# A change to a kernel

A Trainium2 kernel in raw Bass. Each change is traced through the code before it is run; then its result is given, and at the end why.

## The inputs

The reference program's inputs, by name, type and shape:

~~~text
x: float32 [2, 128, 256]
ctx_2048: float32 [2, 2048, 256]
L0_attn_Wq: float32 [256, 256]
L0_attn_Wk: float32 [256, 256]
L0_attn_Wv: float32 [256, 256]
L0_attn_Wo: float32 [256, 256]
L0_attn_gamma: float32 [16]
L0_attn_beta: float32 [16]
L0_ffn_router_w: float32 [256, 16]
L0_ffn_router_b: float32 [16]
L0_ffn_expert_w: float32 [256, 256]
L0_ffn_expert_b: float32 [256]
L1_xattn_q_w: float32 [256, 2048]
L1_xattn_q_b: float32 [2048]
L1_xattn_k_w: float32 [256, 2048]
L1_xattn_k_b: float32 [2048]
L1_xattn_v_w: float32 [256, 2048]
L1_xattn_v_b: float32 [2048]
L1_xattn_ki_w: float32 [256, 2048]
L1_xattn_ki_b: float32 [2048]
L1_xattn_vi_w: float32 [256, 2048]
L1_xattn_vi_b: float32 [2048]
L1_xattn_o_w: float32 [2048, 256]
L1_xattn_o_b: float32 [256]
L1_xattn_nq_s: float32 [2048]
L1_xattn_nkt_s: float32 [2048]
L1_xattn_nki_s: float32 [2048]
L1_attn_Wq: float32 [256, 256]
L1_attn_bq: float32 [256]
L1_attn_Wk: float32 [256, 256]
L1_attn_bk: float32 [256]
L1_attn_Wv: float32 [256, 256]
L1_attn_bv: float32 [256]
L1_attn_Wo: float32 [256, 256]
L1_attn_bo: float32 [256]
L1_ffn_w_gate_up: float32 [2048, 256]
L1_ffn_w_proj: float32 [256, 1024]
~~~

## The kernel

This version passes the check below. Parts that the changes do not touch are left out, as marked.

~~~python
from collections import namedtuple
from contextlib import ExitStack
import concourse.bass as bass
from concourse import mybir
ALU = mybir.AluOpType
ACT = mybir.ActivationFunctionType
F32 = mybir.dt.float32
F32R = mybir.dt.float32r
BF16 = mybir.dt.bfloat16
U32 = mybir.dt.uint32
X_AXIS = mybir.AxisListType.X
P = 128
# ... lines 13 to 17 left out
HEADS = 16
HD = D // HEADS
HPC = P // HD
INNER = HEADS * P
BANK = 512
# ... lines 23 to 38 left out
def perceiver_kernel(nc, a, out, last_stage="F"):
    ctx = ExitStack()
    with ctx:
# ... lines 42 to 55 left out
        quarter = sb("quarter", [P, HPC])
        ones = sb("ones", [P, P])
        lo_row = sb("lo_row", [3, 1])
        junk = sb("junk", [P, BANK])
# ... lines 60 to 67 left out
        sum_all = sb("sum_all", [P, 2, 1], F32, keys)
        inv_sum = sb("inv_sum", [P, 2, 2], F32, keys)
# ... lines 70 to 109 left out
        q_diag = sb("q_diag", [P, 2, HPC, P], F32, early)
        attn = sb("attn", [P, 2, HPC, P], F32, early)
# ... lines 112 to 199 left out
        signals = """x_in ctx_in0 ctx_in1 vec_in bw_in cw_in const_ready dve_step tp_zero
# ... lines 201 to 203 left out
            qpad_hi_ready qpad_ready scores_ready masked part_max max_ready sum_ready probs_ready pt_psum pt_hi pt_lo pv_done pv_copied ctx_cleared c_pair_hi c_pair_ready sel_ready fin_psum inv_ready x_upd
# ... lines 205 to 218 left out
        def _(sp):
# ... lines 220 to 255 left out
            if "D" in stages:
                sp.wait_ge(s.x_upd, B * HEADS)
# ... lines 258 to 303 left out
        def _(pool):
# ... lines 305 to 324 left out
            done(nc.gpsimd.affine_select(out=quarter[:], in_=quarter[:], compare_op=ALU.is_ge, fill=0.0, base=0,
                                         pattern=[[-HD, HPC]], channel_multiplier=1))
# ... lines 327 to 329 left out
            done(nc.gpsimd.affine_select(out=quarter[:], in_=quarter[:], compare_op=ALU.is_ge, fill=0.0, base=HD - 1,
                                         pattern=[[HD, HPC]], channel_multiplier=-1))
# ... lines 332 to 401 left out
        def _(pe):
# ... lines 403 to 474 left out
                for ic in range(DC):
                    for oc in range(DC):
                        m = nc.tensor.transpose(tp[:, j % 2, ic * D + oc * P:ic * D + (oc + 1) * P],
                                                w4[:, j, oc, ic * P:(ic + 1) * P], ident[:])
                m.then_inc(s.w4T_psum, 1)
            for b in range(B):
                pe.wait_ge(s.kt_hi, (b + 1) * DC * len(KT_GROUPS))
                pe.wait_ge(s.kt_lo, (b + 1) * DC * len(KT_GROUPS))
                pe.wait_ge(s.g_read, 4)
                def key_norms():
                    for t, (first, rows) in enumerate(TILES):
                        k = b * NT + t
                        w = W_IMG if t in IMG_TILES else W_TXT
                        if k >= 4:
                            pe.wait_ge(s.z_read, k - 3)
                        o = z_banks[k % 4][0:rows, 0:D + 2]
                        for c in range(DC):
                            m = split_mm(o, kT_hi[:, c, first:first + rows], kT_lo[:, c, first:first + rows],
                                         g_hi[:, w, c, :], g_lo[:, w, c, :], start=c == 0, stop=c == DC - 1)
                        m.then_inc(s.z_psum, 1)
                    pe.wait_ge(s.z_read, (b + 1) * NT)
                def a_scores(u, k, j, first=False):
                    if j == 0:
                        pe.wait_ge(s.qpad_ready, u + 1)
                    if j % 2 == 0 and not first:
                        pe.wait_ge(s.probs_ready, 2 * u - 1 + j // 2)
                    cols = slice(j * BANK, (j + 1) * BANK)
                    m = split_mm(ps[:, cols], qpad_hi[:, k, :], qpad_lo[:, k, :],
                                 kT_hi[:, k, cols], kT_lo[:, k, cols], start=True, stop=True)
                    if j:
                        m.then_inc(s.scores_ready, 1)
                def a_turn(u, step, first):
                    if step == 0 and not first:
                        pe.wait_ge(s.pt_lo, NG * u - 1)
                    if step == 2 and not first:
                        pe.wait_ge(s.pt_lo, NG * u)
                    if step == 3:
                        pe.wait_ge(s.pt_lo, NG * u + 1)
                    if step == 4:
                        pe.wait_ge(s.pt_lo, NG * u + 3)
                    g = TURN_ORDER[step]
                    for j, t in enumerate(PT_GROUPS[g]):
                        first_key, rows = TILES[t]
                        o = mp[0:rows, 0:P] if g == 4 else tp[0:rows, g % 2, j * P:(j + 1) * P]
                        m = nc.tensor.transpose(o, probs[:, first_key:first_key + rows], ident[:])
                    m.then_inc(s.pt_psum, 1)
                def a_weigh(i, steps):
                    u = HEADS * b + 2 * i + 1
                    for step in steps:
                        pe.wait_ge(s.pt_lo, NG * u + step + 1)
                        if step == 0:
                            pe.wait_ge(s.c_pair_ready, HPC * b + i + 1)
                        for t in PT_GROUPS[TURN_ORDER[step]]:
                            rows = TILES[t][1]
                            for part in (aT_p_hi, aT_p_lo):
                                m = mm(op[0:4 * HD, 0:2 * P], c_pair[0:rows, t, :], part[0:rows, t, :, :],
                                       start=t == 0 and part is aT_p_hi, stop=step == NG - 1 and t == 15 and part is aT_p_lo)
                        if step == NG - 1:
                            m.then_inc(s.pv_done, 1)
                def a_finish(i):
                    pe.wait_ge(s.pv_copied, HPC * b + i + 1)
                    for k in range(2):
                        m = mm(op[:, 2 * P + k * HD:2 * P + (k + 1) * HD], a_out[:, k, :], sel[:, k, :],
                               start=True, stop=True)
                    m.then_inc(s.fin_psum, 1)
                def a_body(i, first=False, last=False):
                    for k in range(2):
                        u = HEADS * b + 2 * i + k
                        nxt = not (last and k == 1)
                        fresh = first and k == 0 and b == 0
                        if nxt:
                            a_scores(u + 1, 1 - k, 2)
                            a_scores(u + 1, 1 - k, 3)
                        pe.wait_ge(s.probs_ready, 2 * u + 2)
                        a_turn(u, 0, fresh)
                        a_turn(u, 1, fresh)
# ... lines 551 to 560 stand in the diff
                    turn = last and b + 1 < B
                    if turn:
                        pe.wait_ge(s.ctx_in1, 64)
                    if not first:
                        pe.wait_ge(s.x_upd, HEADS * b + 2 * i)
                    elif b > 0:
                        pe.wait_ge(s.x_upd, HEADS * b)
                    for step in range(NG if last else 3):
                        if turn:
                            build_kT(b + 1, b + 1, range(2 * step, 2 * step + 2))
                        a_weigh(i, (step,))
                    if last:
                        a_finish(i)
                if b == 0:
                    pe.wait_ge(s.w4T_ready, 4)
                for j in range(4):
                    a_scores(HEADS * b, 0, j, first=b == 0)
                pe.wait_ge(s.hT_ready, 1)
                pe.wait_ge(s.x_upd, HEADS * b) if b else None
                key_norms()
                a_scores(HEADS * b + 1, 1, 0)
                a_scores(HEADS * b + 1, 1, 1)
                a_body(0, first=True)
                with pe.Fori(1, HPC - 1) as i:
                    a_body(i)
                a_body(HPC - 1, last=True)
            if "B" in stages:
                ln_transposes(1)
                pe.wait_ge(s.hT_ready, 2)
                pe.wait_ge(s.w4T_ready, 4)
                for b in range(B):
                    for j, o in enumerate((ps[:, b * BANK:b * BANK + D], ps[:, b * BANK + D:(b + 1) * BANK],
                                           ps[:, (2 + b) * BANK:(2 + b) * BANK + D])):
                        for c in range(DC):
                            m = mm(o, hT[:, c, b * P:(b + 1) * P], w4T[:, j, c, :], start=c == 0, stop=c == DC - 1)
                    m.then_inc(s.b_q_psum, 1)
                pe.wait_ge(s.b_norm, 1)
                for b in range(B):
                    for j in range(2):
                        for c in range(DC):
                            m = nc.tensor.transpose(tp[:, b, (j * DC + c) * P:(j * DC + c + 1) * P],
                                                    qk[:, b, j, c * P:(c + 1) * P], ident[:])
                m.then_inc(s.b_psum_ready, 1)
                pe.wait_ge(s.b_T_ready, 1)
                pe.wait_ge(s.b_v_ready, 1)
                for n in range(B * DC):
                    pe.wait_ge(s.b_diag, n + 1)
                    if n >= 2:
                        pe.wait_ge(s.b_sq, n - 1)
                    for j in range(2):
                        at = (n % 2) * 2 * BANK + j * BANK
                        m = mm(ps[:, at:at + BANK], kTs[:, n // DC, n % DC, :], q_diag[:, n % 2, 4 * j:4 * j + 4, :],
                               start=True, stop=True)
                    m.then_inc(s.b_s_psum, 1)
                for b in range(B):
                    pe.wait_ge(s.b_attn, DC * (b + 1))
                    for h in range(HEADS):
                        m = mm(tp[:, b, h * (HD + 1):(h + 1) * (HD + 1)], attn_m[:, b, h, :], v_one[:, b, h, :],
                               start=True, stop=True)
                    m.then_inc(s.b_o_psum, 1)
                pe.wait_ge(s.b_o_ready, 1)
                for c in range(DC):
                    for b in range(B):
                        m = nc.tensor.transpose(mp[:, c * D + b * P:c * D + (b + 1) * P], o_b[:, b, c * P:(c + 1) * P],
                                                ident[:])
                m.then_inc(s.b_psum_ready, 1)
                pe.wait_ge(s.b_oT_ready, 1)
                for b in range(B):
                    for c in range(DC):
                        m = mm(op[:, b * D:(b + 1) * D], oT_b[:, c, b * P:(b + 1) * P], w4T[:, 3, c, :],
                               start=c == 0, stop=c == DC - 1)
                m.then_inc(s.b_psum_ready, 1)
            if "C" in stages:
                ln_transposes(2)
                pe.wait_ge(s.hT_ready, 3)
                pe.wait_ge(s.cw_in, 64)
# ... lines 637 to 929 left out
                               start=c == 0, stop=c == DC - 1)
                m.then_inc(s.e_psum_ready, 1)
            if "F" in stages:
                ln_transposes(5)
                pe.wait_ge(s.f_h_ready, 1)
                pe.wait_ge(s.f_wT_ready, 6)
                def gate_up(n):
                    b, half = n // 2, n % 2
                    if n >= 2:
                        pe.wait_ge(s.f_act, n - 1)
                    for kind in range(2):
                        o = ps[:, (2 * half + kind) * BANK:(2 * half + kind + 1) * BANK]
                        for c in range(DC):
                            rhs = wgT[:, c, kind * FFN + half * BANK:kind * FFN + (half + 1) * BANK]
                            mm(o, hT_hi[:, c, b * P:(b + 1) * P], rhs, start=c == 0, stop=False)
                            m = mm(o, hT_lo[:, c, b * P:(b + 1) * P], rhs, start=False, stop=c == DC - 1)
                    m.then_inc(s.f_gu_psum, 1)
                def turn_act(n):
                    pe.wait_ge(s.f_act, n + 1)
                    if n >= 2:
                        pe.wait_ge(s.f_aT_lo, n - 1)
                    for j in range(4):
                        m = nc.tensor.transpose(tp[:, n % 2, j * P:(j + 1) * P], h_act[:, n % 2, j * P:(j + 1) * P],
                                                ident[:])
                    m.then_inc(s.f_aT_psum, 1)
                def project(n):
                    b, half = n // 2, n % 2
                    pe.wait_ge(s.f_aT_hi, n + 1)
                    pe.wait_ge(s.f_aT_lo, n + 1)
                    for c in range(4):
                        o, rhs = op[:, b * D:(b + 1) * D], wpT[:, 4 * half + c, :]
                        mm(o, aT_hi[:, n % 2, c, :], rhs, start=half == 0 and c == 0, stop=False)
                        m = mm(o, aT_lo[:, n % 2, c, :], rhs, start=False, stop=half == 1 and c == 3)
                    m.then_inc(s.f_y_psum, 1)
                gate_up(0)
                gate_up(1)
                for n in range(2 * B):
                    turn_act(n)
                    if n + 2 < 2 * B:
                        gate_up(n + 2)
                    project(n)
        @block.scalar
        def _(act):
            sc = nc.scalar
            n_kt = [0]
            def ln_sqrt(n):
                act.wait_ge(s.ln_var, n + 1)
                sc.activation(ln_std[:], ln_var[:], ACT.Sqrt).then_inc(s.ln_std, 1)
            ln_sqrt(0)
            def build_kT(n):
                for c in range(DC):
                    for g, (col, tiles) in enumerate(KT_GROUPS):
                        k = (n * DC + c) * len(KT_GROUPS) + g
                        wide, at = sum(TILES[t][1] for t in tiles), (k % 4) * BANK
                        act.wait_ge(s.kt_psum, k + 1)
                        sc.activation(kT_hi[:, c, col:col + wide], ps[:, at:at + wide], ACT.Copy).then_inc(s.kt_hi, 1)
            build_kT(0)
            def gram(i, slot, first):
                h = 2 * i + slot
                act.wait_ge(s.gwT_psum, h + 1)
                if not first:
                    act.wait_ge(s.g_acc, h - 1)
                sc.activation(gwT_hi[:, slot, :, 0:D], tp[:, slot, :].rearrange("p (w n) -> p w n", w=2),
                              ACT.Copy).then_inc(s.gwT_hi, 1)
            for slot in range(2):
                gram(0, slot, True)
            with act.Fori(1, HEADS // 2) as i:
                for slot in range(2):
                    gram(i, slot, False)
            for j in range(4):
                act.wait_ge(s.w4T_psum, j + 1)
                sc.activation(w4T[:, j, :, :].rearrange("p c n -> p (c n)"), tp[:, j % 2, :], ACT.Copy
                              ).then_inc(s.w4T_ready, 1)
            for b in range(B):
                def a_exp(u, k, halves, first=False):
# ... lines 1005 to 1011 stand in the diff
                        cols = slice(half * KEYS // 2, (half + 1) * KEYS // 2)
                        sc.activation(probs[:, cols], ps[:, cols], ACT.Exp, bias=neg_max[:, k, 0:1],
                                      accum_out=row_sum[:, k, half:half + 1]).then_inc(s.probs_ready, 1)
                def pair_hi(i, first):
                    if not first:
                        act.wait_ge(s.pv_done, HPC * b + i)
                    sc.activation(c_pair[:, :, 0:2 * HD].rearrange("p t (k d) -> p t k d", k=2),
                                  ctx_t[:, b, :, :].rearrange("p t (k n) -> p t k n", k=2)[:, :, :, bass.ds(i * HD, HD)],
                                  ACT.Copy).then_inc(s.c_pair_hi, 1)
                def a_copy_pt(u, k, step):
                    g = TURN_ORDER[step]
                    rows, n = (1, 1) if g == 4 else (P, 4)
                    act.wait_ge(s.pt_psum, NG * u + step + 1)
                    src = mp[0:1, 0:P] if g == 4 else tp[:, g % 2, :]
                    sc.activation(aT_p_hi[0:rows, 4 * g:4 * g + n, k, :], src.rearrange("p (t n) -> p t n", n=P),
                                  ACT.Copy).then_inc(s.pt_hi, 1)
                def copy_sums(i):
                    act.wait_ge(s.pv_done, HPC * b + i + 1)
                    sc.activation(a_out[:].rearrange("p k n -> p (k n)"), op[0:4 * HD, 0:2 * P],
                                  ACT.Copy).then_inc(s.pv_copied, 1)
                def a_body(i, first=False, last=False):
                    for k in range(2):
                        u = HEADS * b + 2 * i + k
                        nxt = not (last and k == 1)
                        for step in range(3):
                            a_copy_pt(u, k, step)
                        if nxt:
                            a_exp(u + 1, 1 - k, (0,))
                        for step in range(3, NG):
                            a_copy_pt(u, k, step)
                        if k == 0 and not first:
                            copy_sums(i - 1)
                        if nxt:
                            a_exp(u + 1, 1 - k, (1,))
                        if k == 0 and not first:
                            pair_hi(i, False)
                a_exp(HEADS * b, 0, range(2), first=b == 0)
                pair_hi(0, b == 0)
                a_body(0, first=True)
                with act.Fori(1, HPC - 1) as i:
                    a_body(i)
                a_body(HPC - 1, last=True)
                if b + 1 < B:
                    build_kT(b + 1)
                copy_sums(HPC - 1)
            if "B" in stages:
                ln_sqrt(1)
                act.wait_ge(s.b_var, 1)
                sc.activation(qk_std[:], qk_var[:], ACT.Sqrt).then_inc(s.b_std, 1)
                for n in range(DC * B):
                    act.wait_ge(s.b_s_psum, n + 1)
                    if n >= 2:
                        act.wait_ge(s.b_attn, n - 1)
                    at = (n % 2) * 2 * BANK
                    sc.activation(attn[:, n % 2, :, :], ps[:, at:at + 2 * BANK].rearrange("p (h n) -> p h n", n=P),
                                  ACT.Square).then_inc(s.b_sq, 1)
            if "C" in stages:
                ln_sqrt(2)
                act.wait_ge(s.c_max, 1)
                for b in range(B):
                    sc.activation(r_exp[:, b, :], logits[:, b, :], ACT.Exp, bias=r_max[:, b:b + 1],
                                  accum_out=r_sum[:, b:b + 1]).then_inc(s.c_exp, 1)
            if "D" in stages:
                ln_sqrt(3)
                act.wait_ge(s.kms_ready, 1)
                sc.activation(k_std[:], k_ms[:], ACT.Sqrt).then_inc(s.kstd_ready, 1)
                def split_context(b):
                    for rows, tiles in KEY_PARTS:
                        i = sc.activation(c_hi[rows, tiles, :], ctx_t[rows, b, tiles, :], ACT.Copy)
                    i.then_inc(s.c_hi_ready, 1)
                def fold_hi(g, slot):
                    act.wait_ge(s.f_psum, g + 1)
                    sc.activation(f_hi[:, slot, :, :, :].rearrange("p w c n -> p (w c n)"), mp[:],
                                  ACT.Copy).then_inc(s.f_hi_ready, 1)
                split_context(0)
# ... lines 1087 to 1118 left out
                        rows, n = (1, 1) if g == 4 else (P, 4)
                        act.wait_ge(s.d_pt_psum, NG * (HEADS * b + h) + k + 1)
                        sc.activation(pT_hi[0:rows, 4 * g:4 * g + n, :],
                                      tp[0:rows, (slot + k) % 2, 0:n * P].rearrange("p (t n) -> p t n", n=P),
                                      ACT.Copy).then_inc(s.d_pt_hi, 1)
                    def copy_out(h):
                        act.wait_ge(s.d_oT_psum, HEADS * b + h + 1)
                        sc.activation(oT_s[:].rearrange("p w c n -> p (w c n)"), mp[:], ACT.Copy).then_inc(s.d_oT_ready, 1)
                    def body(h, slot, prev=True, nxt=True, nxt2=True):
                        copy_pt(h, slot, 0)
                        if prev:
                            copy_out(h - 1)
                        for k in range(1, NG):
                            copy_pt(h, slot, k)
                        if nxt2:
                            fold_hi(HEADS * b + h + 2, slot)
                        if nxt:
                            d_exp(h + 1, 1 - slot)
                    if b > 0:
                        act.wait_ge(s.d_pv, 2 * HEADS * b)
                        split_context(b)
                    d_exp(0, 0)
                    body(0, 0, prev=False)
                    body(1, 1)
                    with act.Fori(1, HEADS // 2 - 1) as i:
                        body(2 * i, 0)
                        body(2 * i + 1, 1)
                    body(HEADS - 2, 0, nxt2=b + 1 < B)
                    body(HEADS - 1, 1, nxt=False, nxt2=b + 1 < B)
                    if b + 1 < B:
                        build_kT(3 + b)
                        copy_r(b + 1)
                    copy_out(HEADS - 1)
            if "E" in stages:
                ln_sqrt(4)
                tp16 = tp[:].rearrange("p s n -> p (s n)").bitcast(BF16)
                for g in range(6):
                    if g == 2:
                        act.wait_ge(s.e_min_ready, 1)
                        sc.activation(e_exp[:].rearrange("p j b d -> p (j b d)"),
                                      e_min[:].rearrange("p j b d -> p (j b d)"), ACT.Exp).then_inc(s.e_exp_ready, 1)
                    act.wait_ge(s.f_wT_psum, g + 1)
                    src = tp16[:, (g % 2) * 2 * BANK:(g % 2 + 1) * 2 * BANK]
                    if g < 4:
                        dst, src = wgT[:, :, g * BANK:(g + 1) * BANK], src.rearrange("p (c n) -> p c n", c=DC)
                    else:
                        dst, src = wpT[:, :, (g - 4) * P:(g - 3) * P], src.rearrange("p (c n) -> p c n", n=P)
                    sc.activation(dst, src, ACT.Copy).then_inc(s.f_wT_ready, 1)
            if "F" in stages:
                ln_sqrt(5)
                def sigmoid(n):
                    act.wait_ge(s.f_gu_psum, n + 1)
                    if n >= 2:
                        act.wait_ge(s.f_used, n - 1)
                    sc.activation(s_sig[:, n % 2, :], ps[:, n % 2 * 2 * BANK:(n % 2 * 2 + 1) * BANK],
                                  ACT.Sigmoid).then_inc(s.f_sig, 1)
                sigmoid(0)
                sigmoid(1)
                for n in range(2 * B):
                    act.wait_ge(s.f_aT_psum, n + 1)
                    if n >= 2:
                        act.wait_ge(s.f_y_psum, n - 1)
                    sc.activation(aT_hi[:, n % 2, :, :].rearrange("p c n -> p (c n)"), tp[:, n % 2, :],
                                  ACT.Copy).then_inc(s.f_aT_hi, 1)
                    if n + 2 < 2 * B:
                        sigmoid(n + 2)
                act.wait_ge(s.f_sq, 1)
                sc.activation(h_std[:], h_ss[:], ACT.Sqrt).then_inc(s.f_std, 1)
        @block.vector
        def _(dve):
            v = nc.vector
            steps = [0]
            def step(ins):
                steps[0] += 1
                ins.then_inc(s.dve_step, 1)
# ... lines 1194 to 1200 stand in the diff
                for b in range(B):
                    step(v.bn_stats(ln_stats[:, b, :], x[:, b, :]))
                    step(v.bn_aggr(ln_mv[:, b, :], ln_stats[:, b, :]))
                v.tensor_scalar(ln_var[:], ln_mv[:, :, 1], 1e-5, None, ALU.add).then_inc(s.ln_var, 1)
            def ln_second(n):
                dve.wait_ge(s.ln_std, n + 1)
                step(v.reciprocal(ln_rstd[:], ln_std[:]))
                for b in range(B):
                    i = v.tensor_scalar(hn[:, b, :], x[:, b, :], ln_mv[:, b, 0:1], ln_rstd[:, b:b + 1],
                                        ALU.subtract, ALU.mult)
                i.then_inc(s.ln_done, 1)
            def ln_third(n):
                dve.wait_ge(s.lnT_psum, n + 1)
                step(v.tensor_copy(hT[:].rearrange("p c n -> p (c n)"), mp[:]))
            def layer_norm(n):
                ln_first(n)
                ln_second(n)
                dve.wait_ge(s.lnT_psum, n + 1)
                v.tensor_copy(hT[:].rearrange("p c n -> p (c n)"), mp[:]).then_inc(s.hT_ready, 1)
                dve.wait_ge(s.hT_ready, n + 1)
            dve.wait_ge(s.vecT_psum, 1)
            step(v.tensor_copy(vec[:].rearrange("p v h -> p (v h)"), mp[:, 0:P]))
            Q_B, K_B, KI_B, V_B, VI_B, NQ, NKT, NKI = range(8)
            step(v.tensor_tensor(qk_s[:, W_TXT, :], vec[:, NQ, :], vec[:, NKT, :], ALU.mult))
            step(v.tensor_tensor(qk_s[:, W_IMG, :], vec[:, NQ, :], vec[:, NKI, :], ALU.mult))
            step(v.tensor_tensor(vb_sum[:], vec[:, V_B, :], vec[:, VI_B, :], ALU.add))
            for w in range(2):
                i = v.tensor_tensor_reduce(junk[:, w * HEADS:(w + 1) * HEADS], vec[:, K_B + w, :], vec[:, K_B + w, :],
                                           1.0, 0.0, ALU.mult, ALU.add, kb_sq[:, w:w + 1])
                i.then_inc(s.kbsq_in, 1)
            dve.wait_ge(s.x_in, 16)
            ln_first(0)
            ln_second(0)
            def build_kT(n):
                for c in range(DC):
                    for g, (col, tiles) in enumerate(KT_GROUPS):
                        k = (n * DC + c) * len(KT_GROUPS) + g
                        wide, at = sum(TILES[t][1] for t in tiles), (k % 4) * BANK
                        dve.wait_ge(s.kt_hi, k + 1)
                        v.tensor_tensor(kT_lo[:, c, col:col + wide], ps[:, at:at + wide],
                                        kT_hi[:, c, col:col + wide].bitcast(F32), ALU.subtract).then_inc(s.kt_lo, 1)
            build_kT(0)
            def gram(i, slot, first):
                h = 2 * i + slot
                if not first:
                    dve.wait_ge(s.g_acc, h - 1)
                v.tensor_copy(gwT_hi[:, slot, :, D:D + 1], vec[:, K_B:K_B + 2, bass.ds(h, 1)]
                              ).then_inc(s.gw_bias, 1)
                dve.wait_ge(s.gw_bias, h + 1)
                dve.wait_ge(s.gwT_hi, h + 1)
                v.tensor_tensor(gwT_lo[:, slot, :, 0:D], tp[:, slot, :].rearrange("p (w n) -> p w n", w=2),
                                gwT_hi[:, slot, :, 0:D].bitcast(F32), ALU.subtract)
                v.tensor_tensor(gwT_lo[:, slot, :, D:D + 1], vec[:, K_B:K_B + 2, bass.ds(h, 1)],
                                gwT_hi[:, slot, :, D:D + 1].bitcast(F32), ALU.subtract).then_inc(s.gwT_lo, 1)
            for slot in range(2):
                gram(0, slot, True)
            with dve.Fori(1, HEADS // 2) as i:
                for slot in range(2):
                    gram(i, slot, False)
            dve.wait_ge(s.g_acc, HEADS)
            for w in range(2):
                for c in range(DC):
                    o = ps[:, (w * DC + c) * BANK:(w * DC + c) * BANK + D + 2]
                    step(v.tensor_copy(g_hi[:, w, c, :], o))
                    v.tensor_tensor(g_lo[:, w, c, :], o, g_hi[:, w, c, :].bitcast(F32), ALU.subtract).then_inc(s.g_read, 1)
            dve.wait_ge(s.kbsq_psum, 1)
            step(v.tensor_copy(kb_sq_all[:], op[:, 0:2]))
            dve.wait_ge(s.lnT_psum, 1)
            v.tensor_copy(hT[:].rearrange("p c n -> p (c n)"), mp[:]).then_inc(s.hT_ready, 1)
            dve.wait_ge(s.hT_ready, 1)
            for b in range(B):
                def key_norms():
                    for t, (first, rows) in enumerate(TILES):
                        k = b * NT + t
                        z = z_banks[k % 4][0:rows, 0:D + 2]
                        dve.wait_ge(s.z_psum, k + 1)
                        step(v.tensor_tensor_reduce(junk[0:rows, 0:D], z[:, 0:D], ctx_t[0:rows, b, t, :], 1.0, 0.0,
                                                    ALU.mult, ALU.add, k_ms[0:rows, b, t:t + 1]))
                        v.scalar_tensor_tensor(k_ms[0:rows, b, t:t + 1], z[:, D:D + 1], 2.0, k_ms[0:rows, b, t:t + 1],
                                               ALU.mult, ALU.add).then_inc(s.z_read, 1)
                def a_qpad(u, k, hh):
                    src = hT[:, k, b * P:(b + 1) * P]
                    v.tensor_scalar(qpad_f[:, k, :], src, quarter[:, bass.ds(hh, 1)], None, ALU.mult)
                    v.tensor_scalar(qpad_hi[:, k, :], src, quarter[:, bass.ds(hh, 1)], None,
                                    ALU.mult).then_inc(s.qpad_hi_ready, 1)
                    dve.wait_ge(s.qpad_hi_ready, u + 1)
                    v.tensor_tensor(qpad_lo[:, k, :], qpad_f[:, k, :], qpad_hi[:, k, :].bitcast(F32),
                                    ALU.subtract).then_inc(s.qpad_ready, 1)
                def a_max(u, k, part):
                    dve.wait_ge(s.scores_ready, 3 * u + part + 1)
                    if part == 2:
                        v.memset(junk[:, 0:1], 0.0)
                        v.copy_predicated(ps[:, KEYS - P:KEYS], future[:].bitcast(U32), fill[:]).then_inc(s.masked, 1)
                        dve.wait_ge(s.masked, u + 1)
                    cols = (slice(0, 2 * BANK), slice(2 * BANK, 3 * BANK), slice(3 * BANK, KEYS))[part]
                    v.tensor_reduce(part_max[:, k, part:part + 1], ps[:, cols], X_AXIS, ALU.max
                                    ).then_inc(s.part_max, 1)
                    if part == 2:
                        dve.wait_ge(s.part_max, 3 * u + 3)
                        v.tensor_reduce(neg_max[:, k, 0:1], part_max[:, k, :], X_AXIS, ALU.max,
                                        negate=True).then_inc(s.max_ready, 1)
                def pair_lo(i):
                    dve.wait_ge(s.c_pair_hi, HPC * b + i + 1)
                    v.tensor_tensor(c_pair[:, :, 2 * HD:4 * HD].rearrange("p t (k d) -> p t k d", k=2),
                                    ctx_t[:, b, :, :].rearrange("p t (k n) -> p t k n", k=2)[:, :, :, bass.ds(i * HD, HD)],
                                    c_pair[:, :, 0:2 * HD].rearrange("p t (k d) -> p t k d", k=2).bitcast(F32),
                                    ALU.subtract).then_inc(s.c_pair_ready, 1)
                def a_copy_pt(u, k, step):
                    g = TURN_ORDER[step]
                    rows, n = (1, 1) if g == 4 else (P, 4)
                    dve.wait_ge(s.pt_hi, NG * u + step + 1)
                    src = mp[0:1, 0:P] if g == 4 else tp[:, g % 2, :]
                    v.tensor_tensor(aT_p_lo[0:rows, 4 * g:4 * g + n, k, :], src.rearrange("p (t n) -> p t n", n=P),
                                    aT_p_hi[0:rows, 4 * g:4 * g + n, k, :].bitcast(F32), ALU.subtract
                                    ).then_inc(s.pt_lo, 1)
                def add_pair(i):
                    dve.wait_ge(s.fin_psum, HPC * b + i + 1)
                    for k in range(2):
                        dst = x[:, b, bass.ds(k * P + i * HD, HD)]
                        v.scalar_tensor_tensor(dst, op[:, 2 * P + k * HD:2 * P + (k + 1) * HD], inv_sum[:, k, 0:1], dst,
                                               ALU.mult, ALU.add).then_inc(s.x_upd, 1)
                def a_body(i, first=False, last=False):
                    for k in range(2):
                        u = HEADS * b + 2 * i + k
                        nxt = not (last and k == 1)
                        if not last:
                            a_qpad(u + 2, k, i + 1)
                        if nxt:
                            a_max(u + 1, 1 - k, 1)
                            a_max(u + 1, 1 - k, 2)
                        for step in range(NG):
# ... lines 1332 to 1347 stand in the diff
                    a_qpad(HEADS * b + k, k, 0)
                for part in range(3):
                    a_max(HEADS * b, 0, part)
                key_norms()
                if b == 0:
                    v.tensor_tensor(sel[:].rearrange("p k d -> p (k d)"), ident[0:4 * HD, 0:2 * HD],
                                    ident[0:4 * HD, 2 * HD:4 * HD], ALU.add).then_inc(s.sel_ready, 1)
                pair_lo(0)
                a_max(HEADS * b + 1, 1, 0)
                a_body(0, first=True)
# ... lines 1358 to 1364 stand in the diff
                step(v.memset(v_one[:], 1.0))
                layer_norm(1)
                heads = B * 2 * HEADS
                def by_head(t):
                    return t[:].rearrange("p b j (h d) -> p (b j h) d", d=HD)
                def over_width(t):
                    return t[:].unsqueeze(2).to_broadcast([P, heads, HD])
                def over_heads(t):
                    return t[:].unsqueeze(1).to_broadcast([P, heads, HD])
                dve.wait_ge(s.bw_in, 16 * 6)
                dve.wait_ge(s.b_q_psum, 2)
                step(v.tensor_tensor(by_head(qk2), ps[:, 0:2 * BANK].rearrange("p (g d) -> p g d", d=HD),
                                     over_heads(gamma), ALU.mult))
                for b in range(B):
                    i = v.tensor_copy(v_one[:, b, :, 0:HD],
                                      ps[:, (2 + b) * BANK:(2 + b) * BANK + D].rearrange("p (h d) -> p h d", d=HD))
                i.then_inc(s.b_v_ready, 1)
                step(v.tensor_tensor(by_head(qk), by_head(qk2), over_heads(beta), ALU.add))
                step(v.tensor_reduce(qk_mean[:], by_head(qk), X_AXIS, ALU.add))
                step(v.tensor_scalar(qk_mean[:], qk_mean[:], 1.0 / HD, None, ALU.mult))
                step(v.tensor_tensor(by_head(qk2), by_head(qk), over_width(qk_mean), ALU.subtract))
                step(v.tensor_tensor(by_head(qk), by_head(qk2), by_head(qk2), ALU.mult))
                step(v.tensor_reduce(qk_var[:], by_head(qk), X_AXIS, ALU.add))
                v.tensor_scalar(qk_var[:], qk_var[:], 1.0 / HD, 1e-5, ALU.mult, ALU.add).then_inc(s.b_var, 1)
                dve.wait_ge(s.b_std, 1)
                step(v.reciprocal(qk_mean[:], qk_std[:]))
                v.tensor_tensor(by_head(qk), by_head(qk2), over_width(qk_mean), ALU.mult).then_inc(s.b_norm, 1)
                dve.wait_ge(s.b_psum_ready, 1)
                step(v.tensor_copy(qT[:].rearrange("p b c n -> p b (c n)"), tp[:, :, 0:D]))
                v.tensor_copy(kTs[:].rearrange("p b c n -> p b (c n)"), tp[:, :, D:2 * D]).then_inc(s.b_T_ready, 1)
                def diagonal(n):
                    if n >= 2:
                        dve.wait_ge(s.b_s_psum, n - 1)
                    v.tensor_tensor(q_diag[:, n % 2, :, :], qT[:, n // DC, n % DC, :].unsqueeze(1).to_broadcast([P, HPC, P]),
                                    quarter[:].unsqueeze(2).to_broadcast([P, HPC, P]), ALU.mult).then_inc(s.b_diag, 1)
                diagonal(0)
                diagonal(1)
                for n in range(B * DC):
                    b, c = n // DC, n % DC
                    dve.wait_ge(s.b_sq, n + 1)
                    v.tensor_tensor(attn_m[:, b, c * HPC:(c + 1) * HPC, :], attn[:, n % 2, :, :],
                                    tril[:].unsqueeze(1).to_broadcast([P, HPC, P]), ALU.mult).then_inc(s.b_attn, 1)
                    if n + 2 < B * DC:
                        diagonal(n + 2)
                dve.wait_ge(s.b_o_psum, 2)
                for b in range(B):
                    o = tp[:, b, 0:HEADS * (HD + 1)].rearrange("p (h e) -> p h e", e=HD + 1)
                    step(v.tensor_scalar(z_inv[:, b, :], o[:, :, HD], 1e-5, None, ALU.add))
                    step(v.reciprocal(z_inv[:, b, :], z_inv[:, b, :]))
                    i = v.tensor_tensor(o_b[:, b, :].rearrange("p (h d) -> p h d", d=HD), o[:, :, 0:HD],
                                        z_inv[:, b, :].unsqueeze(2).to_broadcast([P, HEADS, HD]), ALU.mult)
                i.then_inc(s.b_o_ready, 1)
                dve.wait_ge(s.b_psum_ready, 2)
                v.tensor_copy(oT_b[:].rearrange("p c n -> p (c n)"), mp[:]).then_inc(s.b_oT_ready, 1)
                dve.wait_ge(s.b_psum_ready, 3)
                xf = x[:].rearrange("p b d -> p (b d)")
                step(v.tensor_tensor(xf, op[:], xf, ALU.add))
            if "C" in stages:
                layer_norm(2)
                dve.wait_ge(s.cw_in, 64)
                dve.wait_ge(s.c_psum_ready, 1)
                step(v.tensor_tensor(logits[:], ps[:, 0:B * EXPERTS].rearrange("p (b e) -> p b e", b=B),
                                     rb[:].unsqueeze(1).to_broadcast([P, B, EXPERTS]), ALU.add))
                v.tensor_reduce(r_max[:], logits[:], X_AXIS, ALU.max, negate=True).then_inc(s.c_max, 1)
                dve.wait_ge(s.c_exp, B)
                step(v.reciprocal(r_inv[:], r_sum[:]))
                v.tensor_tensor(r_soft[:], r_exp[:], r_inv[:].unsqueeze(2).to_broadcast([P, B, EXPERTS]),
                                ALU.mult).then_inc(s.c_soft, 1)
                dve.wait_ge(s.c_psum_ready, 3)
                step(v.tensor_copy(rT[:], tp[0:EXPERTS, 0, 0:B * P]))
                step(v.max(top8[:, 0, :], rT[:]))
                step(v.match_replace(rT_a[:], top8[:, 0, :], rT[:], -1.0))
                step(v.max(top8[:, 1, :], rT_a[:]))
                step(v.match_replace(rT_b[:], top8[:, 1, :], rT_a[:], -1.0))
                v.scalar_tensor_tensor(rT_a[:], rT_b[:], 0.0, rT[:], ALU.is_lt, ALU.mult).then_inc(s.c_sel, 1)
# ... lines 1440 to 1449 left out
            if "D" in stages:
# ... lines 1451 to 1456 left out
                step(v.reciprocal(k_r[:], k_std[:]))
# ... lines 1458 to 1503 left out
                step(v.reciprocal(q_r[:], ln_std[:]))
                v.tensor_scalar(q_r[:], q_r[:], float(P) ** -0.5, None, ALU.mult).then_inc(s.q_r, 1)
                dve.wait_ge(s.q_r, 1)
                for b in range(B):
# ... lines 1508 to 1542 left out
                    def body(h, slot, prev=True, nxt=True, nxt2=True, turn=False, wrap=False):
                        g = HEADS * b + h
                        dve.wait_ge(s.d_probs, 2 * g + 2)
                        v.reciprocal(inv_sum[:, slot, :], row_sum[:, slot, :]).then_inc(s.d_inv, 1)
# ... lines 1547 to 1571 left out
                        for w in range(2):
                            v.tensor_scalar(o_s[:, w, :], op[:, w * D:(w + 1) * D], inv_sum[:, slot, w:w + 1], None,
# ... lines 1574 to 1624 left out
            if "F" in stages:
# ... lines 1626 to 1652 left out
                step(v.reciprocal(h_r[:], h_std[:]))
# ... lines 1654 to 1677 left out
~~~

## The check

Each version is built for the chip and then run in the instruction-level simulator with its race detector on. The run must end, and the outputs must be finite and agree with the reference within bounds. A version can fail by a data race, a semaphore race, a deadlock, NaN or inf, wrong values, a read of memory that it has not written, or a refusal by the build. The simulator fills memory that was never written with NaN and refuses most reads of bytes that still belong to an earlier tile. The race detector takes semaphore waits and drains, with what follows from them, as order. Queue order serves between TensorE's matmuls and transposes, except in the row-tile case below; on another engine it does not order a compute instruction's write after an earlier compute instruction's read, whatever the distance. It also counts as data races, when nothing orders them, two engines on one PSUM bank and 32-partition quadrant, reads included; two matmuls from different row tiles of one tiling mode into one bank and quadrant; and two Pool instructions in which different Q7 cores both read or both write the same 16 partitions, the cores being counted from each operand's start partition. A wait on an engine's compute instruction covers its earlier compute instructions. Most reads of SBUF or PSUM bytes last written under another tensor's name are refused, padding included.

## Change 1, to the kernel above

~~~diff
--- before.py
+++ after.py
@@ -551,10 +551,10 @@
                         a_turn(u, 2, fresh)
                         if k == 0 and not first:
                             a_weigh(i - 1, range(3, NG))
+                        if k == 1 and not first:
+                            a_finish(i - 1)
                         a_turn(u, 3, fresh)
                         a_turn(u, 4, fresh)
-                        if k == 0 and not first:
-                            a_finish(i - 1)
                         if not last:
                             a_scores(u + 2, k, 0)
                             a_scores(u + 2, k, 1)
@@ -1005,7 +1005,7 @@
                     if 0 in halves:
                         act.wait_ge(s.max_ready, u + 1)
                         if not first:
-                            act.wait_ge(s.inv_ready, u)
+                            act.wait_ge(s.sum_ready, u)
                     for half in halves:
                         if not first:
                             act.wait_ge(s.pt_psum, NG * u - 2 + 2 * half)
@@ -1194,7 +1194,7 @@
                 dve.wait_ge(s.dve_step, steps[0])
             v.memset(tp[:], 0.0).then_inc(s.tp_zero, 1)
             v.memset(k_ms[:], 1.0).then_inc(s.tp_zero, 1)
-            v.memset(sum_all[:], 1.0).then_inc(s.inv_ready, 1)
+            v.memset(sum_all[:], 1.0).then_inc(s.sum_ready, 1)
             step(v.memset(gwT_hi[:].bitcast(F32), 0.0))
             step(v.memset(gwT_lo[:].bitcast(F32), 0.0))
             def ln_first(n):
@@ -1332,16 +1332,19 @@
                             if k == 1 and not first and step == 3:
                                 pair_lo(i)
                             a_copy_pt(u, k, step)
-                        if k == 0 and not first:
-                            dve.wait_ge(s.inv_ready, u + 1)
-                            add_pair(i - 1)
                         if not last:
                             a_max(u + 2, k, 0)
                         dve.wait_ge(s.probs_ready, 2 * u + 2)
                         v.tensor_tensor(sum_all[:, k, :], row_sum[:, k, 0:1], row_sum[:, k, 1:2], ALU.add
                                         ).then_inc(s.sum_ready, 1)
-                        dve.wait_ge(s.sum_ready, u + 1)
-                        v.reciprocal(inv_sum[:, k, 0:1], sum_all[:, k, :]).then_inc(s.inv_ready, 1)
+                        if k == 1:
+                            if not first:
+                                dve.wait_ge(s.inv_ready, HPC * b + i)
+                                add_pair(i - 1)
+                                dve.wait_ge(s.x_upd, HEADS * b + 2 * i)
+                                v.memset(junk[:, 1:2], 0.0)
+                            dve.wait_ge(s.sum_ready, u + 2)
+                            v.reciprocal(inv_sum[:, :, 0:1], sum_all[:]).then_inc(s.inv_ready, 1)
                         if last and k == 1 and b + 1 < B:
                             build_kT(b + 1)
                 for k in range(2):
@@ -1358,7 +1361,7 @@
                 with dve.Fori(1, HPC - 1) as i:
                     a_body(i)
                 a_body(HPC - 1, last=True)
-                dve.wait_ge(s.inv_ready, HEADS * (b + 1) + 1)
+                dve.wait_ge(s.inv_ready, HPC * (b + 1))
                 add_pair(HPC - 1)
             dve.wait_ge(s.x_upd, B * HEADS)
             if "B" in stages:
~~~

### Trace

1. The diff, hunk by hunk.
 - PE `a_body`: `a_finish(i - 1)` moves from k == 0 (after turn 4) to k == 1 (between turns 2 and 3). It touches `op` columns 2P onward, `pv_copied`, `fin_psum`.
 - ACT `a_exp`: the wait becomes `sum_ready >= u` instead of `inv_ready >= u`.
 - DVE start: the memset of `sum_all` now increments `sum_ready`, so that one starts at 1 and `inv_ready` at 0.
 - DVE `a_body`: `add_pair(i - 1)` moves from k == 0 to k == 1 after the sum. One `reciprocal` per pair covers both slots, and a memset of `junk[:, 1:2]` and an `x_upd` wait are added.
 - DVE after the last body: the wait is `inv_ready >= HPC * (b + 1)`.

2. Sizes. `q_diag[..., 4 * j:4 * j + 4, :]` for j = 0, 1 against `HPC` gives HPC = 8, HD = 16, D = 256, consistent with HEADS = 16 and eight pairs per batch. `op[0:4*HD, 0:2*P]` is 64 partitions by 256 columns; `a_finish` writes columns 256 to 287 on 128 partitions, in the same 2 KiB bank.

3. `sum_ready` counts. The memset gives 1, and the sum of head v makes it v + 2. `a_exp(u)` waits for u, meaning heads 0 to u - 2 are summed. It overwrites `row_sum[:, k, ...]`, last used by head u - 2. For u = 1 the value 1 comes from the memset; u = 2 needs head 0's sum; u = 16 (b = 1) needs head 14's, the previous user of slot 0. On DVE, `wait_ge(s.sum_ready, u + 2)` with odd u is exactly the count after head u's own sum (u = 1: 3; u = 17: 19; u = 31: 33). Every increment comes from DVE, in its order, so no foreign increment can satisfy these waits early.

4. `inv_ready` counts. Pair i of batch b brings it to 8b + i + 1. In body i, before its own reciprocal, the wait is for 8b + i: for b = 0, i = 1 it is 1, after pair 0; for i = 7 it is 7; after the batch, 8. For b = 1, i = 1 it is 9, and the count after pair 0 of that batch is 9. Each matches.

5. Is `inv_sum` overwritten while `add_pair(i - 1)` reads it? Its two instructions bring `x_upd` to 16b + 2i (two per earlier pair), and `dve.wait_ge(s.x_upd, HEADS * b + 2 * i)` stands before the reciprocal. For i = 1, b = 0 that is 2. In the first body no add runs there; the batch-end `add_pair(HPC - 1)` of b = 0 precedes b = 1's first reciprocal, with `a_qpad`'s `dve.wait_ge(s.qpad_hi_ready, u + 1)` between. That waits on a later DVE instruction and covers the earlier reads.

6. Is `sum_all` rewritten under the reciprocal's read? Head 2(i + 1) writes slot 0 after pair i's reciprocal. In between, `a_qpad` waits for its own `qpad_hi_ready`, a DVE instruction issued after the reciprocal. In the last body there is no `a_qpad`, but `a_max(u + 1, 1 - k, 2)` has `dve.wait_ge(s.masked, u + 1)`, again a later DVE instruction. That write is ordered. The removed k == 0 wait on `sum_ready` is replaced for its only reader by the wait for u + 2, which covers both sums.

7. Operands. `sum_all[:]` is [P, 2, 1] and `inv_sum[:, :, 0:1]` of [P, 2, 2] is [P, 2, 1]; both are fp32 SBUF operands for VectorE. Both slots were written by the two sums, and `add_pair` reads only column 0. The memset writes `junk[:, 1:2]`; `a_max` writes column 0 only, and `key_norms` writes `junk[0:rows, 0:D]` through `step`, which waits. Nothing printed reads these junk bytes.

8. PE accumulation. Would the moved `a_finish`, with `start=True`, clear `has_written` under an open group? The Trainium skill's PSUM page says a `first_mm` clears bits over the whole bank in the quadrants written, so this matters. Group i - 1 opens at the end of body i - 1 (steps 0 to 2) and closes in body i, k == 0, by `a_weigh(i - 1, range(3, NG))`. Group i opens only after the k loop of body i. The new spot, k == 1, lies between them. The last body runs all steps and then `a_finish(i)`. No open group is cut.

9. Bank conflicts on `op`. ACT's `copy_sums(i - 1)` read ends before `a_finish` through `pv_copied`. DVE's read starts after `fin_psum`. PE's next write there is `a_weigh(i, ...)`, behind `pe.wait_ge(s.x_upd, HEADS * b + 2 * i)`: for i = 1 that is 2, reached only by both adds of pair 0. At i = 7 it is 14, and for b = 1's first body `x_upd >= 16`; `key_norms` of b = 1 also sits behind 16. `copy_sums(i)` needs `pv_done`, raised after that PE wait. `a_out` is rewritten by that same copy, thus after `a_finish(i - 1)` finished on PE.

10. Deadlock, body i, k == 1, odd u. PE reaches `a_finish(i - 1)` after `probs_ready >= 2u + 2`; ACT issues `copy_sums(i - 1)` before that second half of exp u, so `pv_copied` adds no new dependency. PE then turns 3 and 4 and issues `a_scores(u + 2, 1, 0)`, needing `probs_ready >= 2u + 3`: ACT's `a_exp(u + 1, (0,))`, which needs `max_ready` (early in DVE's body), `sum_ready >= u + 1` (head u - 1 summed in the preceding k) and turn 2 of u. None waits on the moved add. DVE runs its five copies and `a_max(u + 2, 1, 0)`, satisfied by `a_scores(u + 2, 1, 1)`, which PE issues before its `x_upd` wait. DVE then sums, adds and raises `x_upd`, and PE goes on to weigh.

11. Last body: DVE skips `a_max(u + 2)`, adds pair 6, then runs the reciprocal and `build_kT(b + 1)`. PE's `build_kT` follows its `x_upd >= 16b + 14` wait, which the add meets before DVE's `build_kT` begins. Afterwards PE's `a_finish(7)` gives `fin_psum` 8(b + 1), the final `add_pair` runs, and x_upd reaches 16(b + 1). No cycle appears.

12. Other consumers. The printed D code uses `d_inv`, not `inv_ready`; whether a left-out line waits on `inv_ready` or `sum_ready` is not visible. Readers of `x` stand behind `x_upd >= B * HEADS`, whose total is unchanged. `neg_max` still relies on `probs_ready >= 2u + 2` in every DVE body.

13. Weighing: no fault was found. The riskiest new access is the pair-wide reciprocal overwriting `inv_sum` just after `add_pair` read it, closed by `dve.wait_ge(s.x_upd, HEADS * b + 2 * i)`. Next is the later read of `op`, closed by PE's `x_upd` wait. The forecast is that the version passes.

Verdict before the run: it passes the check (chance of passing: 88 in 100).

### Result

The version passed the check.

## Why change 1 passed

A near version failed with a data race:

~~~text
RaceCondition: Single-core race (core 0)
WRITE(inv_sum) without proper synchronization with prior op READ(inv_sum) which is DVE instruction #218, but this WRITE is only synchronized with DVE instructions through #217.
[cut]
~~~

From that version to this one:

~~~diff
--- before.py
+++ after.py
@@ -1342,4 +1342,6 @@
                                 dve.wait_ge(s.inv_ready, HPC * b + i)
                                 add_pair(i - 1)
+                                dve.wait_ge(s.x_upd, HEADS * b + 2 * i)
+                                v.memset(junk[:, 1:2], 0.0)
                             dve.wait_ge(s.sum_ready, u + 2)
                             v.reciprocal(inv_sum[:, :, 0:1], sum_all[:]).then_inc(s.inv_ready, 1)
~~~

The easiest break was the pair-wide `v.reciprocal(inv_sum[:, :, 0:1], sum_all[:])`, issued just after `add_pair(i - 1)` has read both slots of `inv_sum`. By the check's rule, queue order on DVE does not order a write after an earlier read, so a wait must.

The near version lacked `dve.wait_ge(s.x_upd, HEADS * b + 2 * i)` and the junk memset. Its remaining `dve.wait_ge(s.sum_ready, u + 2)` covers DVE only up to the second sum, which stands before `add_pair`. That fits the message: the write is ordered through #217 while the read is #218. Likely #217 is that sum and #218 the first add; the message does not say.

In this version both adds of pair i - 1 bring `x_upd` to 16b + 2i, so the wait covers both reads. The two runs differ by the wait and the memset together. By the stated rule the wait alone orders the write; a version without the memset was not run. In the first body no add stands before the reciprocal.

On a chip. No chip run of this version is shown, and a pass in the simulator leaves that open.

The trace in hindsight. The forecast was right. Step 5 decided it: it asked whether `inv_sum` is overwritten under `add_pair`'s read and closed this with the `x_upd` wait at 16b + 2i, the hazard that the near version's message names. Step 13 singled out the same access. Recounted: `sum_ready` reaches u + 2 after head u's sum, `inv_ready` is 8b + i before pair i's reciprocal, and `a_scores(u + 2, 1, 0)` needs 2u + 3. The pass settles, for the simulator, the moved `a_finish`, the `op` bank order and the deadlock question, and step 12's doubt about `inv_ready` or `sum_ready` in left-out lines.

To carry over. When a reciprocal that overwrites a buffer is moved behind instructions of the same Vector queue that read it, check that a wait reaches the last of those readers; a wait met by an instruction before them does not order the write.
